# A change to a kernel

A Trainium2 kernel in Tile for eight cores. Each change is traced through the code before it is run; then its result is given, and at the end why.

## The inputs

From the reference program:

~~~python
kernel_name = 'mk_audio_tower_d1_tok_audfeat512_r4_164f15'
~~~

The reference program's inputs, by name, type and shape, before any split over the cores:

~~~text
x: bfloat16 [64, 512, 128]
L0_tok_W0: bfloat16 [128, 1024]
L0_tok_b0: bfloat16 [128]
L0_tok_pos0: bfloat16 [1, 127, 128]
L0_tok_W1: bfloat16 [128, 2048]
L0_tok_b1: bfloat16 [128]
L0_tok_pos1: bfloat16 [1, 63, 128]
L0_tok_W2: bfloat16 [128, 4096]
L0_tok_b2: bfloat16 [128]
L0_tok_pos2: bfloat16 [1, 31, 128]
L0_tok_scale_emb: bfloat16 [3, 128]
L0_attn_W_qkv: bfloat16 [128, 1536]
L0_attn_W_out: bfloat16 [512, 128]
L0_attn_b_out: bfloat16 [128]
L0_ffn_gate_w: bfloat16 [8, 128]
L0_ffn_gate_b: bfloat16 [8]
L0_ffn_sw1: bfloat16 [2, 512, 128]
L0_ffn_sb1: bfloat16 [2, 512]
L0_ffn_sw2: bfloat16 [2, 128, 512]
L0_ffn_sb2: bfloat16 [2, 128]
L0_ffn_rw1: bfloat16 [8, 512, 128]
L0_ffn_rb1: bfloat16 [8, 512]
L0_ffn_rw2: bfloat16 [8, 128, 512]
L0_ffn_rb2: bfloat16 [8, 128]
~~~

## The kernel

This version passes the check below.

~~~python
import numpy as np
import concourse.tile as tile
from concourse import mybir, bass
AX = ("core_a", "core_b", "hbm")
BF = mybir.dt.bfloat16
F32 = mybir.dt.float32
H16 = mybir.dt.float16
ALU = mybir.AluOpType
ACT = mybir.ActivationFunctionType
X = mybir.AxisListType.X
NT = 221
G = 4
GC = 2 * NT
SEG = [(0, 127, 4, 8), (127, 63, 8, 16), (190, 31, 16, 32)]
def input_shard_spec():
    return {"x": (AX, None, None)}
def kernel(tc, ins, outs):
    nc = tc.nc
    out = outs[0]
    PS = bass.MemoryType.PSUM
    from contextlib import ExitStack
    es = ExitStack()
    with es:
        cp = es.enter_context(tc.tile_pool(name="const", bufs=1))
        wk = es.enter_context(tc.tile_pool(name="work", bufs=2))
        zp = es.enter_context(tc.tile_pool(name="zp", bufs=2, space=PS))
        mp = es.enter_context(tc.tile_pool(name="mp", bufs=3, space=PS))
        rp = es.enter_context(tc.tile_pool(name="rp", bufs=1, space=PS))
        ident = nc.inline_tensor(np.eye(128, dtype=np.float32), name="ident_np")
        idb = cp.tile([128, 128], BF, name="idb")
        nc.gpsimd.dma_start(idb[:], ident[:])
        idh = cp.tile([128, 128], H16, name="idh")
        nc.vector.tensor_copy(idh[:], idb[:])
        k8 = np.arange(1, 9, dtype=np.float32)
        invk_np = nc.inline_tensor(np.tile(1.0 / k8, (128, 4)).astype(np.float32), name="invk_np")
        invk = cp.tile([128, 32], F32, name="invk")
        nc.gpsimd.dma_start(invk[:], invk_np[:])
        rst_np = nc.inline_tensor(np.tile((np.arange(8) != 0).astype(np.float32), (128, 4)), name="rst_np")
        rst = cp.tile([128, 32], F32, name="rst")
        nc.gpsimd.dma_start(rst[:], rst_np[:])
        def const(name, arr, dt):
            t = cp.tile(list(arr.shape), dt, name=name)
            src = nc.inline_tensor(np.ascontiguousarray(arr.astype(np.float32)), name=name + "_np")
            nc.gpsimd.dma_start(t[:], src[:])
            return t
        r128 = np.arange(128)
        tri = const("tri", r128[:, None] < r128[None, :], H16)
        iota16 = const("iota16", np.tile(np.arange(1, 17), (128, 1)), F32)
        hmask = const("hmask", -1.0 * ((r128[:, None] // 16) == (np.arange(512)[None, :] // 64)).reshape(128, 4, 128), F32)
        k16 = np.arange(16)
        invk16 = const("invk16", np.tile(1.0 / (k16 + 1), (128, 1)), F32)
        rst16 = const("rst16", np.tile(k16 != 0, (128, 1)), F32)
        ones128 = cp.tile([128, 128], H16, name="ones128")
        nc.vector.memset(ones128[:], 1.0)
        errA = cp.tile([128, 8, 16], F32, name="errA")
        errS = cp.tile([128, 8], F32, name="errS")
        c8b = [cp.tile([128, 2, 8, 8], F32, name=f"c8_{i}") for i in range(2)]
        ntb = [cp.tile([128, 2, 8], F32, name=f"nt_{i}") for i in range(2)]
        Pzb = [cp.tile([128, 2, 4, 64], H16, name=f"Pz_{i}") for i in range(2)]
        for i in range(2):
            nc.gpsimd.memset(c8b[i][:], 0.0)
            nc.gpsimd.memset(ntb[i][:], -1.0)
            nc.gpsimd.memset(Pzb[i][:], 0.0)
        ebase = cp.tile([128, 32], F32, name="ebase")
        nc.gpsimd.memset(ebase[:], float(np.e))
        mhalf = cp.tile([128, 4], F32, name="mhalf")
        nc.vector.memset(mhalf[:], -0.5)
        ones1 = cp.tile([1, 128], BF, name="ones1")
        nc.vector.memset(ones1[:], 1.0)
        xT = cp.tile([128, 1, 4096], BF, name="xT")
        WT = [cp.tile([128, 8 * 2 ** i, 128], BF, name=f"WT{i}") for i in range(3)]
        xf = ins["x"].rearrange("b t f -> (b t) f")
        nc.sync.dma_start_transpose(xT[:, :, 0:2048], xf[0:2048, :])
        for i in range(3):
            nc.sync.dma_start_transpose(WT[i][:], ins[f"L0_tok_W{i}"][:, :])
        xv = xT[:].rearrange("p o (b t) -> p (o b) t", t=512)
        posT = cp.tile([128, NT], F32, name="posT")
        for i, (o, n, s, T) in enumerate(SEG):
            pt = wk.tile([128, 128], BF, name="pt")
            nc.scalar.dma_start(pt[:n, :], ins[f"L0_tok_pos{i}"][0, :, :])
            bs = wk.tile([128, 2], BF, name="bs")
            nc.scalar.dma_start(bs[:, 0:1], ins[f"L0_tok_b{i}"][:].rearrange("(d o) -> d o", o=1))
            nc.scalar.dma_start(bs[:, 1:2], ins["L0_tok_scale_emb"][i, :].rearrange("(d o) -> d o", o=1))
            ps = mp.tile([128, 512], BF, name="mm")
            nc.tensor.transpose(ps[:, :n], pt[:n, :], idb[:n, :n])
            bsum = wk.tile([128, 1], F32, name="bsum")
            nc.vector.tensor_tensor(bsum[:], bs[:, 0:1], bs[:, 1:2], op=ALU.add)
            nc.vector.tensor_scalar(posT[:, o:o + n], ps[:, :n], bsum[:], None, op0=ALU.add)
        wqkv = cp.tile([128, 1536], BF, name="wqkv")
        nc.scalar.dma_start(wqkv[:], ins["L0_attn_W_qkv"][:, :])
        wout = cp.tile([128, 4, 128], BF, name="wout")
        nc.scalar.dma_start(wout[:], ins["L0_attn_W_out"].rearrange("(c p) d -> p c d", p=128))
        bout = cp.tile([128, 128], BF, name="bout")
        nc.scalar.dma_start(bout[:], ins["L0_attn_b_out"].rearrange("(o d) -> o d", o=1).to_broadcast([128, 128]))
        hT = cp.tile([128, G, 512], H16, name="hT")
        nc.vector.memset(hT[:, :, GC:], 0.0)
        NA = 4
        Abuf = [cp.tile([128, 8, 256], H16, name=f"A{i}") for i in range(NA)]
        for a in Abuf:
            nc.gpsimd.memset(a[:], 0.0)
        hTok = cp.tile([128, G, 4, 128], H16, name="hTok")
        h2 = cp.tile([128, G, 4, 128], F32, name="h2")
        fin = cp.tile([128, G, 512], BF, name="fin")
        every = cp.tile([128, G, 8, 512], BF, name="every")
        W1T = cp.tile([128, 10, 512], BF, name="W1T")
        W2T = cp.tile([128, 4, 10, 128], BF, name="W2T")
        b1T = cp.tile([128, 40], F32, name="b1T")
        gwT = cp.tile([128, 8], BF, name="gwT")
        gb = cp.tile([128, 8], BF, name="gb")
        sb2 = cp.tile([2, 128], BF, name="sb2")
        ones2 = cp.tile([2, 128], BF, name="ones2")
        rb2 = cp.tile([8, 128], BF, name="rb2")
        def load_ffn():
            nc.sync.dma_start_transpose(W1T[:, 0:2, :].rearrange("p e f -> p (e f)").unsqueeze(1), ins["L0_ffn_sw1"].rearrange("e f d -> (e f) d"))
            nc.sync.dma_start_transpose(W1T[:, 2:10, :].rearrange("p e f -> p (e f)").unsqueeze(1), ins["L0_ffn_rw1"].rearrange("e f d -> (e f) d"))
            nc.sync.dma_start_transpose(W2T[:, :, 0:2, :].rearrange("p c e d -> p c (e d)"), ins["L0_ffn_sw2"].rearrange("e d f -> (e d) f"))
            nc.sync.dma_start_transpose(W2T[:, :, 2:10, :].rearrange("p c e d -> p c (e d)"), ins["L0_ffn_rw2"].rearrange("e d f -> (e d) f"))
            b1n = cp.tile([40, 128], BF, name="b1n")
            nc.scalar.dma_start(b1n[0:8, :], ins["L0_ffn_sb1"].rearrange("e (c p) -> (e c) p", p=128))
            nc.scalar.dma_start(b1n[8:40, :], ins["L0_ffn_rb1"].rearrange("e (c p) -> (e c) p", p=128))
            ps = mp.tile([128, 512], BF, name="mm")
            nc.tensor.transpose(ps[:, :40], b1n[:], idb[:40, :40])
            nc.vector.tensor_copy(b1T[:], ps[:, :40])
            gwn = cp.tile([8, 128], BF, name="gwn")
            nc.scalar.dma_start(gwn[:], ins["L0_ffn_gate_w"][:, :])
            ps = mp.tile([128, 512], BF, name="mm")
            nc.tensor.transpose(ps[:, :8], gwn[:], idb[:8, :8])
            nc.vector.tensor_copy(gwT[:], ps[:, :8])
            nc.scalar.dma_start(gb[:], ins["L0_ffn_gate_b"].rearrange("(o d) -> o d", o=1).to_broadcast([128, 8]))
            nc.scalar.dma_start(sb2[:], ins["L0_ffn_sb2"][:, :])
            nc.vector.memset(ones2[:], 1.0)
            nc.scalar.dma_start(rb2[:], ins["L0_ffn_rb2"][:, :])
        def embed(H):
            for i, (o, n, s, T) in enumerate(SEG):
                ps = mp.tile([128, 512], F32, name="mm")
                for t in range(T):
                    nc.tensor.matmul(ps[:, :4 * n].rearrange("p (b n) -> p b n", b=4), WT[i][:, t, :],
                                     xv[:, 4 * H:4 * H + 4, t:t + s * (n - 1) + 1:s], start=t == 0, stop=t == T - 1)
                for g in range(2):
                    ov = hT[:, 2 * H + g, :GC].rearrange("p (b n) -> p b n", b=2)[:, :, o:o + n]
                    iv = ps[:, 2 * g * n:2 * (g + 1) * n].rearrange("p (b n) -> p b n", b=2)
                    pv = posT[:, o:o + n].unsqueeze(1).to_broadcast([128, 2, n])
                    nc.vector.tensor_tensor(ov, iv, pv, op=ALU.add)
                yield
        def layernorm(src, dst, tag):
            st = wk.tile([128, 4, 6], F32, name="st" + tag)
            mv = wk.tile([128, 4, 2], F32, name="mv" + tag)
            for c in range(4):
                nc.vector.bn_stats(st[:, c, :], src[:, c, :])
            for c in range(4):
                nc.vector.bn_aggr(mv[:, c, :], st[:, c, :])
            rs = wk.tile([128, 4], F32, name="rs" + tag)
            nc.gpsimd.tensor_scalar(rs[:], mv[:, :, 1], 1e-5, None, op0=ALU.add)
            nc.gpsimd.tensor_tensor(rs[:], rs[:], mhalf[:], op=ALU.pow)
            yield
            for c in range(4):
                nc.vector.tensor_scalar(dst[:, c, :], src[:, c, :], mv[:, c, 0:1], rs[:, c:c + 1], op0=ALU.subtract, op1=ALU.mult)
        qkv = {}
        OTs = {}
        ATd = {}
        IM = (128, NT - 128)
        xnTs = {}
        def preA(g):
            if g == 0:
                pt = mp.tile([128, 512], H16, name="mm")
                for c in range(4):
                    nc.tensor.transpose(pt[:, c * 128:(c + 1) * 128], hT[:, g, c * 128:(c + 1) * 128], idh[:])
                nc.scalar.copy(hTok[:, g].rearrange("p c d -> p (c d)"), pt[:])
            else:
                nc.sync.dma_start_transpose(hTok[:, g], hT[:, g, :])
            yield
            xn = wk.tile([128, 4, 128], H16, name="xn")
            yield from layernorm(hTok[:, g], xn[:], "1")
            nc.gpsimd.tensor_tensor(h2[:, g], hTok[:, g], bout[:].unsqueeze(1).to_broadcast([128, 4, 128]), op=ALU.add)
            xnT = wk.tile([128, 512], H16, name="xnT")
            xnTs[g] = xnT
            if g == 0:
                pt = mp.tile([128, 512], H16, name="mm")
                for c in range(4):
                    nc.tensor.transpose(pt[:, c * 128:(c + 1) * 128], xn[:, c, :], idh[:])
                    nc.scalar.copy(xnT[:, c * 128:(c + 1) * 128], pt[:, c * 128:(c + 1) * 128])
            else:
                for c in range(4):
                    nc.sync.dma_start_transpose(xnT[:, c * 128:(c + 1) * 128].unsqueeze(1), xn[:, c, :])
            yield
        def preB(g):
            xnT = xnTs[g]
            qk = wk.tile([128, 8, GC], H16, name="qk")
            v = wk.tile([128, 2, 2, 512], H16, name="v")
            qkv[g] = (qk, v)
            for c in (0, 4, 1, 5, 2, 6, 3, 7):
                ps = mp.tile([128, 512], F32, name="mm")
                nc.tensor.matmul(ps[:, :GC], wqkv[:, c * 128:(c + 1) * 128], xnT[:, :GC], start=True, stop=True)
                nc.scalar.activation(qk[:, c, :], ps[:, :GC], ACT.Copy, scale=0.125 if c < 4 else 1.0)
                if c in (5, 7):
                    yield
            for b in range(2):
                for jc in range(2):
                    jn = IM[jc]
                    ps = mp.tile([128, 512], F32, name="mm")
                    nc.tensor.matmul(ps[:jn, :], xnT[:, b * NT + jc * 128:b * NT + jc * 128 + jn], wqkv[:, 1024:1536], start=True, stop=True)
                    nc.scalar.activation(v[:jn, b, jc, :], ps[:jn, :], ACT.Copy)
                yield
        def s1(B):
            g, b = divmod(B, 2)
            qk, v = qkv[g]
            A2 = [Abuf[(2 * B + it) % NA] for it in range(2)]
            c8 = c8b[B % 2]
            nt = ntb[B % 2]
            for it in range(2):
                im = IM[it]
                A = A2[it]
                for quad in range(2):
                    z = zp.tile([128, 2, 512], F32, name="z")
                    for hp in range(2):
                        for par in range(2):
                            c = quad * 2 + hp
                            nc.tensor.matmul(z[:im, par, hp * NT:(hp + 1) * NT],
                                             qk[par * 64:par * 64 + 64, c, b * NT + it * 128:b * NT + it * 128 + im],
                                             qk[par * 64:par * 64 + 64, 4 + c, b * NT:(b + 1) * NT], start=True, stop=True)
                    for hp in range(2):
                        for par in range(2):
                            hh = quad * 4 + hp * 2 + par
                            nc.vector.max(c8[:im, it, hh, :], z[:im, par, hp * NT:(hp + 1) * NT])
                    yield
                    q4 = slice(quad * 4, quad * 4 + 4)
                    cs = wk.tile([128, 4, 8], F32, name="cs")
                    csf = cs[:im].rearrange("p a b -> p (a b)")
                    nc.vector.tensor_tensor_scan(csf, rst[:im], c8[:im, it, q4, :].rearrange("p a b -> p (a b)"), 0.0, op0=ALU.mult, op1=ALU.add)
                    nc.vector.scalar_tensor_tensor(csf, csf, -1.0, invk[:im], op0=ALU.add, op1=ALU.mult)
                    nc.vector.tensor_reduce(nt[:im, it, q4], cs[:im], axis=X, op=ALU.max, negate=True)
                    for hp in range(2):
                        for par in range(2):
                            hh = quad * 4 + hp * 2 + par
                            nc.scalar.activation(A[:im, hh, :NT], z[:im, par, hp * NT:(hp + 1) * NT], ACT.Relu, bias=nt[:im, it, hh:hh + 1])
                    yield
                AT = wk.tile([128, 16, 128], H16, name="AT", bufs=4)
                ir = 128 if it == 0 else 96
                nc.sync.dma_start_transpose(AT[:, :, :ir], A[:ir].rearrange("p h j -> p (h j)"))
                ATd.setdefault(B, []).append(AT)
        def s2(B):
            g, b = divmod(B, 2)
            qk, v = qkv[g]
            A2 = [Abuf[(2 * B + it) % NA] for it in range(2)]
            c8 = c8b[B % 2]
            nt = ntb[B % 2]
            Pz = Pzb[B % 2]
            fl = wk.tile([128, 2, 8], H16, name="fl")
            nc.vector.scalar_tensor_tensor(fl[:], c8[:, :, :, 7], -1.0, nt[:], op0=ALU.mult, op1=ALU.is_lt)
            pr_ = mp.tile([128, 512], F32, name="mm")
            nc.tensor.matmul(pr_[:, 0:8], tri[:], fl[:, 0, :], start=True, stop=True)
            nc.tensor.matmul(pr_[:, 8:16], tri[:], fl[:, 1, :], start=True, stop=False)
            nc.tensor.matmul(pr_[:, 8:16], ones128[:], fl[:, 0, :], start=False, stop=True)
            sid = errA[:, B]
            nc.vector.scalar_tensor_tensor(sid, pr_[:, 0:16], 1.0, fl[:].rearrange("p a b -> p (a b)"), op0=ALU.add, op1=ALU.mult)
            diag = Pz[:].rearrange("p i b x -> p (i b) x")
            dg = bass.AP(diag.tensor, diag.offset, [diag.ap[0], [64, 8], [48, 2], [1, 16]])
            Pc = wk.tile([128, 16, 16], H16, name="Pc")
            nc.vector.tensor_tensor(Pc[:], iota16[:].unsqueeze(1).to_broadcast([128, 16, 16]), sid.unsqueeze(2).to_broadcast([128, 16, 16]), op=ALU.is_equal)
            nc.gpsimd.tensor_copy(dg, Pc[:].rearrange("p (a b) x -> p a b x", b=2))
            yield
            R = rp.tile([128, 512], F32, name="R")
            for it in range(2):
                for par in range(2):
                    for blk in range(4):
                        nc.tensor.matmul(R[blk * 32:blk * 32 + 32, :NT], Pz[:IM[it], it, blk, par * 32:par * 32 + 32], A2[it][:IM[it], blk * 2 + par, :NT],
                                         start=(it == 0 and par == 0), stop=(it == 1 and par == 1), skip_group_check=True, tile_position=(0, blk * 32))
            pT = mp.tile([128, 512], H16, name="mm")
            for it in range(2):
                nc.tensor.transpose(pT[:, it * 128:(it + 1) * 128], Pc[:, it * 8:(it + 1) * 8, :].rearrange("p h x -> p (h x)"), idh[:])
            PT = wk.tile([128, 256], H16, name="PT")
            nc.scalar.copy(PT[:], pT[:, :256])
            yield
            c16 = wk.tile([128, 16], F32, name="c16")
            z2 = wk.tile([128, NT], F32, name="z2")
            nc.vector.max(c16[:, 0:8], R[:, :NT])
            nc.vector.match_replace(z2[:], c16[:, 0:8], R[:, :NT], -1e30)
            nc.vector.max(c16[:, 8:16], z2[:])
            cs2 = wk.tile([128, 16], F32, name="cs2")
            nc.vector.tensor_tensor_scan(cs2[:], rst16[:], c16[:], 0.0, op0=ALU.mult, op1=ALU.add)
            nc.vector.scalar_tensor_tensor(cs2[:], cs2[:], -1.0, invk16[:], op0=ALU.add, op1=ALU.mult)
            delta = wk.tile([128, 1], F32, name="delta")
            nc.vector.tensor_reduce(delta[:], cs2[:], axis=X, op=ALU.max)
            nc.vector.tensor_scalar(delta[:], delta[:], 0.0, None, op0=ALU.max)
            nc.gpsimd.tensor_tensor(errS[:, B:B + 1], c16[:, 15:16], delta[:], op=ALU.subtract)
            Rm = wk.tile([128, 256], H16, name="Rm")
            nc.vector.tensor_scalar(Rm[:, :NT], R[:, :NT], delta[:], None, op0=ALU.min)
            yield
            pR = mp.tile([128, 512], H16, name="mm")
            for jc in range(2):
                nc.tensor.transpose(pR[:IM[jc], jc * 128:(jc + 1) * 128], Rm[:, jc * 128:jc * 128 + IM[jc]], idh[:])
            RT = wk.tile([128, 256], H16, name="RT")
            nc.scalar.copy(RT[:, :128], pR[:, :128])
            nc.scalar.copy(RT[:IM[1], 128:], pR[:IM[1], 128:256])
            yield
            pO = mp.tile([128, 512], F32, name="mm")
            for jc in range(2):
                for blk in range(4):
                    nc.tensor.matmul(pO[blk * 32:blk * 32 + 32, :128], RT[:IM[jc], jc * 128 + blk * 32:jc * 128 + blk * 32 + 32], v[:IM[jc], b, jc, blk * 128:(blk + 1) * 128],
                                     start=jc == 0, stop=jc == 1, skip_group_check=True, tile_position=(0, blk * 32))
            Ou = wk.tile([128, 128], F32, name="Ou")
            nc.scalar.copy(Ou[:], pO[:, :128])
            yield
            Oc = wk.tile([128, 4, 128], H16, name="Oc")
            nc.gpsimd.tensor_tensor(Oc[:], Ou[:].unsqueeze(1).to_broadcast([128, 4, 128]), hmask[:], op=ALU.mult)
            yield
            ATs = ATd[B]
            if b == 0:
                OTs[g] = wk.tile([128, 4, GC], H16, name="OT")
            OT = OTs[g]
            for p2 in range(2):
                ps = mp.tile([128, 512], F32, name="mm")
                for pp in range(2):
                    pr = p2 * 2 + pp
                    nc.tensor.matmul(ps[:, pp * NT:(pp + 1) * NT], Oc[:, pr, :], PT[:, :NT], start=True, stop=False, skip_group_check=True)
                    for it in range(2):
                        im = IM[it]
                        for jc in range(2):
                            jn = IM[jc]
                            for par in range(2):
                                h = pr * 2 + par
                                nc.tensor.matmul(ps[par * 64:par * 64 + 64, pp * NT + it * 128:pp * NT + it * 128 + im],
                                                 v[:jn, b, jc, h * 64:(h + 1) * 64], ATs[it][:jn, h * 2 + jc, :im],
                                                 start=False, stop=jc == 1, skip_group_check=True)
                nc.vector.tensor_copy(OT[:, p2 * 2:p2 * 2 + 2, b * NT:(b + 1) * NT], ps[:, :2 * NT].rearrange("p (a n) -> p a n", a=2))
                yield
            if b == 1:
                ps = mp.tile([128, 512], F32, name="mm")
                for c in range(4):
                    cm = 128 if c < 3 else GC - 384
                    for k in range(4):
                        nc.tensor.matmul(ps[:cm, c * 128:(c + 1) * 128], OT[:, k, c * 128:c * 128 + cm], wout[:, k, :], start=k == 0, stop=k == 3)
                nc.vector.tensor_tensor(h2[:, g, 0:3], ps[:, :384].rearrange("p (c d) -> p c d", d=128), h2[:, g, 0:3], op=ALU.add)
                nc.vector.tensor_tensor(h2[:58, g, 3], ps[:58, 384:], h2[:58, g, 3], op=ALU.add)
                yield
        def ffn(g):
            xn = wk.tile([128, 4, 128], H16, name="xn2")
            yield from layernorm(h2[:, g], xn[:], "2")
            yield
            pt = mp.tile([128, 512], H16, name="mm")
            for c in range(4):
                nc.tensor.transpose(pt[:, c * 128:(c + 1) * 128], xn[:, c, :], idh[:])
            xT2 = wk.tile([128, 512], H16, name="xT2")
            nc.vector.tensor_copy(xT2[:], pt[:])
            yield
            pg = mp.tile([128, 512], F32, name="mm")
            for c in range(4):
                nc.tensor.matmul(pg[:, c * 8:(c + 1) * 8], xT2[:, c * 128:(c + 1) * 128], gwT[:], start=True, stop=True)
            lg = wk.tile([128, 4, 8], F32, name="lg")
            nc.vector.tensor_tensor(lg[:], pg[:, :32].rearrange("p (c e) -> p c e", e=8), gb[:].unsqueeze(1).to_broadcast([128, 4, 8]), op=ALU.add)
            m8 = wk.tile([128, 4, 8], F32, name="m8")
            for c in range(4):
                nc.vector.max(m8[:, c, :], lg[:, c, :])
            ex = wk.tile([128, 4, 8], F32, name="ex")
            nc.vector.tensor_tensor(ex[:], lg[:], m8[:, :, 0:1].to_broadcast([128, 4, 8]), op=ALU.subtract)
            nc.scalar.activation(ex[:], ex[:], ACT.Tanh, scale=0.5)
            yield
            den = wk.tile([128, 4, 8], F32, name="den")
            nc.vector.tensor_scalar(den[:], ex[:], -1.0, 1.0, op0=ALU.mult, op1=ALU.add)
            nc.vector.reciprocal(den[:], den[:])
            nc.vector.scalar_tensor_tensor(ex[:], ex[:], 1.0, den[:], op0=ALU.add, op1=ALU.mult)
            sm = wk.tile([128, 4], F32, name="sm")
            nc.vector.tensor_reduce(sm[:], ex[:], axis=X, op=ALU.add)
            nc.vector.reciprocal(sm[:], sm[:])
            mk = wk.tile([128, 4, 8], F32, name="mk")
            nc.vector.tensor_tensor(mk[:], lg[:], m8[:, :, 1:2].to_broadcast([128, 4, 8]), op=ALU.is_ge)
            nc.vector.tensor_tensor(ex[:], ex[:], mk[:], op=ALU.mult)
            cwt = wk.tile([128, 4, 8], F32, name="cwt")
            nc.vector.tensor_tensor(cwt[:], ex[:], sm[:].unsqueeze(2).to_broadcast([128, 4, 8]), op=ALU.mult)
            cwb = wk.tile([128, 4, 8], BF, name="cwb")
            nc.vector.tensor_copy(cwb[:], cwt[:])
            yield
            pcw = mp.tile([128, 512], BF, name="mm")
            for c in range(4):
                nc.tensor.transpose(pcw[:8, c * 128:(c + 1) * 128], cwb[:, c, :], idb[:])
            cwT = wk.tile([8, 512], BF, name="cwT")
            nc.vector.tensor_copy(cwT[:], pcw[:8, :])
            yield
            acc = wk.tile([128, 4, 128], F32, name="acc")
            hrs = {}
            for e in range(10):
                hr = wk.tile([128, 4, GC], H16, name="hr", bufs=3)
                for c in range(4):
                    ps = mp.tile([128, 512], F32, name="mm")
                    nc.tensor.matmul(ps[:, :GC], W1T[:, e, c * 128:(c + 1) * 128], xT2[:, :GC], start=True, stop=True)
                    nc.scalar.activation(hr[:, c, :], ps[:, :GC], ACT.Gelu, bias=b1T[:, e * 4 + c:e * 4 + c + 1])
                hrs[e] = hr
                yield
                if e == 0:
                    continue
                ps = mp.tile([128, 512], F32, name="mm")
                for c in range(4):
                    cm = 128 if c < 3 else GC - 384
                    es_ = [0, 1] if e == 1 else [e]
                    first = True
                    if e == 1:
                        nc.tensor.matmul(ps[:cm, c * 128:(c + 1) * 128], ones2[:, :cm], sb2[:], start=True, stop=False)
                        nc.tensor.matmul(ps[:cm, c * 128:(c + 1) * 128], cwT[:, c * 128:c * 128 + cm], rb2[:], start=False, stop=False)
                        first = False
                    for ee in es_:
                        for k in range(4):
                            nc.tensor.matmul(ps[:cm, c * 128:(c + 1) * 128], hrs[ee][:, k, c * 128:c * 128 + cm], W2T[:, k, ee, :], start=first, stop=(ee == es_[-1] and k == 3))
                            first = False
                if e == 1:
                    nc.vector.tensor_tensor(acc[:, 0:3], ps[:, :384].rearrange("p (c d) -> p c d", d=128), h2[:, g, 0:3], op=ALU.add)
                    nc.vector.tensor_tensor(acc[:58, 3], ps[:58, 384:], h2[:58, g, 3], op=ALU.add)
                else:
                    for c in range(4):
                        cm = 128 if c < 3 else GC - 384
                        dst = acc[:cm, c, :] if e < 9 else fin[:cm, g, c * 128:(c + 1) * 128]
                        nc.vector.scalar_tensor_tensor(dst, ps[:cm, c * 128:(c + 1) * 128], cwt[:cm, c, e - 2:e - 1], acc[:cm, c, :], op0=ALU.mult, op1=ALU.add)
        nc.gpsimd.memset(fin[:, :, 384:], 0.0)
        def run(*gens):
            gens = [list_steps(x) for x in gens]
            pos = [0.0] * len(gens)
            live = [True] * len(gens)
            while any(live):
                k = min((i for i in range(len(gens)) if live[i]), key=lambda i: pos[i])
                try:
                    next(gens[k][0])
                    pos[k] += 1.0 / gens[k][1]
                except StopIteration:
                    live[k] = False
        def list_steps(x):
            return x
        def take(it, n):
            for _ in range(n):
                try:
                    yield next(it)
                except StopIteration:
                    return
        NH = 6
        run((embed(0), 3))
        run((preA(0), 3))
        nc.sync.dma_start_transpose(xT[:, :, 2048:], xf[2048:, :])
        run((preB(0), 4))
        load_ffn()
        F = {}
        body = []
        for k in range(10):
            jobs = []
            if k < 8:
                jobs.append((s1(k), 8))
            if 1 <= k < 9:
                jobs.append((s2(k - 1), 10 + (k % 2 == 0)))
            if k == 0:
                def both():
                    yield from preA(1)
                    yield from embed(1)
                jobs.append((both(), 6))
            if k % 2 == 0 and 2 <= k <= 4:
                jobs.append((preA((k + 2) // 2), 3))
            if k % 2 == 1 and k < 7:
                jobs.append((preB((k + 1) // 2), 4))
            if k % 2 == 1 and k >= 3:
                f = (k - 3) // 2
                F[f] = ffn(f)
                jobs.append((take(F[f], NH), NH))
            f = (k - 4) // 2
            if k >= 4:
                jobs.append((take(F[f], 5 + k % 2), 5 + k % 2))
            run(*jobs)
        for f in F.values():
            run((f, 11))
        ov = out.rearrange("(r b) t d -> r (b t) d", r=8)
        for g in range(G):
            with tc.collective(replica_groups=[list(range(8))], shared_outs=[every[:, g]], sems=1) as cc:
                inc = cc.remote_dma_broadcast_einops(every[:, g], fin[:, g], remote_sem=cc.sems[0], repeat="R p f -> S p R f")
                cc.wait_inc(cc.sems[0], inc, acquire=[every[:, g]])
            for c in range(4):
                cm = 128 if c < 3 else GC - 384
                r0 = g * GC + c * 128
                eng = nc.sync if c % 2 == 0 else nc.scalar
                eng.dma_start(ov[:, r0:r0 + cm, :].rearrange("r p d -> p r d"), every[:cm, g, :, c * 128:(c + 1) * 128])
~~~

## The check

Each version is built for the chip and then run in the instruction-level simulator with its race detector on. The run must end, and the outputs must be finite and agree with the reference within bounds. A version can fail by a data race, a semaphore race, a deadlock, NaN or inf, wrong values, a read of memory that it has not written, or a refusal by the build. The simulator fills memory that was never written with NaN and refuses most reads of bytes that still belong to an earlier tile. Tile gives a tile its slot at its first write; tiles of one tag take their slots in the order in which the code first writes them, while other ready work may be reordered; a deadlock over slots is found when the kernel is built. The race detector takes semaphore waits and drains, with what follows from them, as order. Queue order serves between TensorE's matmuls and transposes, except in the row-tile case below; on another engine it does not order a compute instruction's write after an earlier compute instruction's read, whatever the distance. It also counts as data races, when nothing orders them, two engines on one PSUM bank and 32-partition quadrant, reads included; two matmuls from different row tiles of one tiling mode into one bank and quadrant; and two Pool instructions in which different Q7 cores both read or both write the same 16 partitions, the cores being counted from each operand's start partition. A wait on an engine's compute instruction covers its earlier compute instructions. Most reads of SBUF or PSUM bytes last written under another tensor's name are refused, padding included.

## Change 1, to the kernel above

~~~diff
--- before.py
+++ after.py
@@ -188,56 +188,64 @@
             qk = wk.tile([128, 8, GC], H16, name="qk")
             v = wk.tile([128, 2, 2, 512], H16, name="v")
             qkv[g] = (qk, v)
-            for c in (0, 4, 1, 5, 2, 6, 3, 7):
-                ps = mp.tile([128, 512], F32, name="mm")
-                nc.tensor.matmul(ps[:, :GC], wqkv[:, c * 128:(c + 1) * 128], xnT[:, :GC], start=True, stop=True)
-                nc.scalar.activation(qk[:, c, :], ps[:, :GC], ACT.Copy, scale=0.125 if c < 4 else 1.0)
-                if c in (5, 7):
-                    yield
-            for b in range(2):
-                for jc in range(2):
-                    jn = IM[jc]
+            work = [("q", c, 0) for c in (0, 4, 1, 5, 2, 6, 3, 7)] + [("v", b, jc) for b in range(2) for jc in range(2)]
+            for i in range(0, 12, 2):
+                for kind, c, jc in work[i:i + 2]:
                     ps = mp.tile([128, 512], F32, name="mm")
-                    nc.tensor.matmul(ps[:jn, :], xnT[:, b * NT + jc * 128:b * NT + jc * 128 + jn], wqkv[:, 1024:1536], start=True, stop=True)
-                    nc.scalar.activation(v[:jn, b, jc, :], ps[:jn, :], ACT.Copy)
-                yield
-        def s1(B):
-            g, b = divmod(B, 2)
-            qk, v = qkv[g]
-            A2 = [Abuf[(2 * B + it) % NA] for it in range(2)]
-            c8 = c8b[B % 2]
-            nt = ntb[B % 2]
-            for it in range(2):
+                    if kind == "q":
+                        nc.tensor.matmul(ps[:, :GC], wqkv[:, c * 128:(c + 1) * 128], xnT[:, :GC], start=True, stop=True)
+                        nc.scalar.activation(qk[:, c, :], ps[:, :GC], ACT.Copy, scale=0.125 if c < 4 else 1.0)
+                    else:
+                        nc.tensor.matmul(ps[:IM[jc], :], xnT[:, c * NT + jc * 128:c * NT + jc * 128 + IM[jc]], wqkv[:, 1024:1536], start=True, stop=True)
+                        nc.scalar.activation(v[:IM[jc], c, jc, :], ps[:IM[jc], :], ACT.Copy)
+                yield
+        def s1all():
+            zs = {}
+            def zmm(q):
+                B, r = divmod(q, 4)
+                it, quad = divmod(r, 2)
+                g, b = divmod(B, 2)
+                qk = qkv[g][0]
                 im = IM[it]
-                A = A2[it]
-                for quad in range(2):
-                    z = zp.tile([128, 2, 512], F32, name="z")
-                    for hp in range(2):
-                        for par in range(2):
-                            c = quad * 2 + hp
-                            nc.tensor.matmul(z[:im, par, hp * NT:(hp + 1) * NT],
-                                             qk[par * 64:par * 64 + 64, c, b * NT + it * 128:b * NT + it * 128 + im],
-                                             qk[par * 64:par * 64 + 64, 4 + c, b * NT:(b + 1) * NT], start=True, stop=True)
-                    for hp in range(2):
-                        for par in range(2):
-                            hh = quad * 4 + hp * 2 + par
-                            nc.vector.max(c8[:im, it, hh, :], z[:im, par, hp * NT:(hp + 1) * NT])
-                    yield
-                    q4 = slice(quad * 4, quad * 4 + 4)
-                    cs = wk.tile([128, 4, 8], F32, name="cs")
-                    csf = cs[:im].rearrange("p a b -> p (a b)")
-                    nc.vector.tensor_tensor_scan(csf, rst[:im], c8[:im, it, q4, :].rearrange("p a b -> p (a b)"), 0.0, op0=ALU.mult, op1=ALU.add)
-                    nc.vector.scalar_tensor_tensor(csf, csf, -1.0, invk[:im], op0=ALU.add, op1=ALU.mult)
-                    nc.vector.tensor_reduce(nt[:im, it, q4], cs[:im], axis=X, op=ALU.max, negate=True)
-                    for hp in range(2):
-                        for par in range(2):
-                            hh = quad * 4 + hp * 2 + par
-                            nc.scalar.activation(A[:im, hh, :NT], z[:im, par, hp * NT:(hp + 1) * NT], ACT.Relu, bias=nt[:im, it, hh:hh + 1])
-                    yield
-                AT = wk.tile([128, 16, 128], H16, name="AT", bufs=4)
-                ir = 128 if it == 0 else 96
-                nc.sync.dma_start_transpose(AT[:, :, :ir], A[:ir].rearrange("p h j -> p (h j)"))
-                ATd.setdefault(B, []).append(AT)
+                z = zp.tile([128, 2, 512], F32, name="z")
+                zs[q] = z
+                for hp in range(2):
+                    for par in range(2):
+                        c = quad * 2 + hp
+                        nc.tensor.matmul(z[:im, par, hp * NT:(hp + 1) * NT],
+                                         qk[par * 64:par * 64 + 64, c, b * NT + it * 128:b * NT + it * 128 + im],
+                                         qk[par * 64:par * 64 + 64, 4 + c, b * NT:(b + 1) * NT], start=True, stop=True)
+            zmm(0)
+            for q in range(32):
+                B, r = divmod(q, 4)
+                it, quad = divmod(r, 2)
+                im = IM[it]
+                A = Abuf[(2 * B + it) % NA]
+                c8 = c8b[B % 2]
+                nt = ntb[B % 2]
+                z = zs.pop(q)
+                if q < 31:
+                    zmm(q + 1)
+                for hp in range(2):
+                    for par in range(2):
+                        nc.vector.max(c8[:im, it, quad * 4 + hp * 2 + par, :], z[:im, par, hp * NT:(hp + 1) * NT])
+                q4 = slice(quad * 4, quad * 4 + 4)
+                cs = wk.tile([128, 4, 8], F32, name="cs")
+                csf = cs[:im].rearrange("p a b -> p (a b)")
+                nc.vector.tensor_tensor_scan(csf, rst[:im], c8[:im, it, q4, :].rearrange("p a b -> p (a b)"), 0.0, op0=ALU.mult, op1=ALU.add)
+                nc.vector.scalar_tensor_tensor(csf, csf, -1.0, invk[:im], op0=ALU.add, op1=ALU.mult)
+                nc.vector.tensor_reduce(nt[:im, it, q4], cs[:im], axis=X, op=ALU.max, negate=True)
+                yield
+                for hp in range(2):
+                    for par in range(2):
+                        hh = quad * 4 + hp * 2 + par
+                        nc.scalar.activation(A[:im, hh, :NT], z[:im, par, hp * NT:(hp + 1) * NT], ACT.Relu, bias=nt[:im, it, hh:hh + 1])
+                if quad == 1:
+                    AT = wk.tile([128, 16, 128], H16, name="AT", bufs=4)
+                    ir = 128 if it == 0 else 96
+                    nc.sync.dma_start_transpose(AT[:, :, :ir], A[:ir].rearrange("p h j -> p (h j)"))
+                    ATd.setdefault(B, []).append(AT)
+                yield
         def s2(B):
             g, b = divmod(B, 2)
             qk, v = qkv[g]
@@ -247,10 +255,11 @@
             Pz = Pzb[B % 2]
             fl = wk.tile([128, 2, 8], H16, name="fl")
             nc.vector.scalar_tensor_tensor(fl[:], c8[:, :, :, 7], -1.0, nt[:], op0=ALU.mult, op1=ALU.is_lt)
-            pr_ = mp.tile([128, 512], F32, name="mm")
+            pr_ = rp.tile([128, 512], F32, name="r")
             nc.tensor.matmul(pr_[:, 0:8], tri[:], fl[:, 0, :], start=True, stop=True)
             nc.tensor.matmul(pr_[:, 8:16], tri[:], fl[:, 1, :], start=True, stop=False)
             nc.tensor.matmul(pr_[:, 8:16], ones128[:], fl[:, 0, :], start=False, stop=True)
+            yield
             sid = errA[:, B]
             nc.vector.scalar_tensor_tensor(sid, pr_[:, 0:16], 1.0, fl[:].rearrange("p a b -> p (a b)"), op0=ALU.add, op1=ALU.mult)
             diag = Pz[:].rearrange("p i b x -> p (i b) x")
@@ -259,23 +268,25 @@
             nc.vector.tensor_tensor(Pc[:], iota16[:].unsqueeze(1).to_broadcast([128, 16, 16]), sid.unsqueeze(2).to_broadcast([128, 16, 16]), op=ALU.is_equal)
             nc.gpsimd.tensor_copy(dg, Pc[:].rearrange("p (a b) x -> p a b x", b=2))
             yield
-            R = rp.tile([128, 512], F32, name="R")
+            pT = rp.tile([128, 512], H16, name="r")
+            for it in range(2):
+                nc.tensor.transpose(pT[:, it * 128:(it + 1) * 128], Pc[:, it * 8:(it + 1) * 8, :].rearrange("p h x -> p (h x)"), idh[:])
+            yield
+            PT = wk.tile([128, 256], H16, name="PT")
+            nc.scalar.copy(PT[:], pT[:, :256])
+            R = rp.tile([128, 512], F32, name="r")
             for it in range(2):
                 for par in range(2):
                     for blk in range(4):
                         nc.tensor.matmul(R[blk * 32:blk * 32 + 32, :NT], Pz[:IM[it], it, blk, par * 32:par * 32 + 32], A2[it][:IM[it], blk * 2 + par, :NT],
                                          start=(it == 0 and par == 0), stop=(it == 1 and par == 1), skip_group_check=True, tile_position=(0, blk * 32))
-            pT = mp.tile([128, 512], H16, name="mm")
-            for it in range(2):
-                nc.tensor.transpose(pT[:, it * 128:(it + 1) * 128], Pc[:, it * 8:(it + 1) * 8, :].rearrange("p h x -> p (h x)"), idh[:])
-            PT = wk.tile([128, 256], H16, name="PT")
-            nc.scalar.copy(PT[:], pT[:, :256])
             yield
             c16 = wk.tile([128, 16], F32, name="c16")
             z2 = wk.tile([128, NT], F32, name="z2")
             nc.vector.max(c16[:, 0:8], R[:, :NT])
             nc.vector.match_replace(z2[:], c16[:, 0:8], R[:, :NT], -1e30)
             nc.vector.max(c16[:, 8:16], z2[:])
+            yield
             cs2 = wk.tile([128, 16], F32, name="cs2")
             nc.vector.tensor_tensor_scan(cs2[:], rst16[:], c16[:], 0.0, op0=ALU.mult, op1=ALU.add)
             nc.vector.scalar_tensor_tensor(cs2[:], cs2[:], -1.0, invk16[:], op0=ALU.add, op1=ALU.mult)
@@ -286,21 +297,22 @@
             Rm = wk.tile([128, 256], H16, name="Rm")
             nc.vector.tensor_scalar(Rm[:, :NT], R[:, :NT], delta[:], None, op0=ALU.min)
             yield
-            pR = mp.tile([128, 512], H16, name="mm")
+            pR = rp.tile([128, 512], H16, name="r")
             for jc in range(2):
                 nc.tensor.transpose(pR[:IM[jc], jc * 128:(jc + 1) * 128], Rm[:, jc * 128:jc * 128 + IM[jc]], idh[:])
+            yield
             RT = wk.tile([128, 256], H16, name="RT")
             nc.scalar.copy(RT[:, :128], pR[:, :128])
             nc.scalar.copy(RT[:IM[1], 128:], pR[:IM[1], 128:256])
             yield
-            pO = mp.tile([128, 512], F32, name="mm")
+            pO = rp.tile([128, 512], F32, name="r")
             for jc in range(2):
                 for blk in range(4):
                     nc.tensor.matmul(pO[blk * 32:blk * 32 + 32, :128], RT[:IM[jc], jc * 128 + blk * 32:jc * 128 + blk * 32 + 32], v[:IM[jc], b, jc, blk * 128:(blk + 1) * 128],
                                      start=jc == 0, stop=jc == 1, skip_group_check=True, tile_position=(0, blk * 32))
+            yield
             Ou = wk.tile([128, 128], F32, name="Ou")
             nc.scalar.copy(Ou[:], pO[:, :128])
-            yield
             Oc = wk.tile([128, 4, 128], H16, name="Oc")
             nc.gpsimd.tensor_tensor(Oc[:], Ou[:].unsqueeze(1).to_broadcast([128, 4, 128]), hmask[:], op=ALU.mult)
             yield
@@ -309,7 +321,7 @@
                 OTs[g] = wk.tile([128, 4, GC], H16, name="OT")
             OT = OTs[g]
             for p2 in range(2):
-                ps = mp.tile([128, 512], F32, name="mm")
+                ps = rp.tile([128, 512], F32, name="r")
                 for pp in range(2):
                     pr = p2 * 2 + pp
                     nc.tensor.matmul(ps[:, pp * NT:(pp + 1) * NT], Oc[:, pr, :], PT[:, :NT], start=True, stop=False, skip_group_check=True)
@@ -322,30 +334,33 @@
                                 nc.tensor.matmul(ps[par * 64:par * 64 + 64, pp * NT + it * 128:pp * NT + it * 128 + im],
                                                  v[:jn, b, jc, h * 64:(h + 1) * 64], ATs[it][:jn, h * 2 + jc, :im],
                                                  start=False, stop=jc == 1, skip_group_check=True)
+                yield
                 nc.vector.tensor_copy(OT[:, p2 * 2:p2 * 2 + 2, b * NT:(b + 1) * NT], ps[:, :2 * NT].rearrange("p (a n) -> p a n", a=2))
-                yield
             if b == 1:
-                ps = mp.tile([128, 512], F32, name="mm")
+                ps = rp.tile([128, 512], F32, name="r")
                 for c in range(4):
                     cm = 128 if c < 3 else GC - 384
                     for k in range(4):
                         nc.tensor.matmul(ps[:cm, c * 128:(c + 1) * 128], OT[:, k, c * 128:c * 128 + cm], wout[:, k, :], start=k == 0, stop=k == 3)
+                yield
                 nc.vector.tensor_tensor(h2[:, g, 0:3], ps[:, :384].rearrange("p (c d) -> p c d", d=128), h2[:, g, 0:3], op=ALU.add)
                 nc.vector.tensor_tensor(h2[:58, g, 3], ps[:58, 384:], h2[:58, g, 3], op=ALU.add)
-                yield
-        def ffn(g):
+        heads = {}
+        def head(g):
             xn = wk.tile([128, 4, 128], H16, name="xn2")
             yield from layernorm(h2[:, g], xn[:], "2")
             yield
             pt = mp.tile([128, 512], H16, name="mm")
             for c in range(4):
                 nc.tensor.transpose(pt[:, c * 128:(c + 1) * 128], xn[:, c, :], idh[:])
+            yield
             xT2 = wk.tile([128, 512], H16, name="xT2")
             nc.vector.tensor_copy(xT2[:], pt[:])
             yield
             pg = mp.tile([128, 512], F32, name="mm")
             for c in range(4):
                 nc.tensor.matmul(pg[:, c * 8:(c + 1) * 8], xT2[:, c * 128:(c + 1) * 128], gwT[:], start=True, stop=True)
+            yield
             lg = wk.tile([128, 4, 8], F32, name="lg")
             nc.vector.tensor_tensor(lg[:], pg[:, :32].rearrange("p (c e) -> p c e", e=8), gb[:].unsqueeze(1).to_broadcast([128, 4, 8]), op=ALU.add)
             m8 = wk.tile([128, 4, 8], F32, name="m8")
@@ -373,34 +388,38 @@
             pcw = mp.tile([128, 512], BF, name="mm")
             for c in range(4):
                 nc.tensor.transpose(pcw[:8, c * 128:(c + 1) * 128], cwb[:, c, :], idb[:])
+            yield
             cwT = wk.tile([8, 512], BF, name="cwT")
             nc.vector.tensor_copy(cwT[:], pcw[:8, :])
-            yield
+            heads[g] = (xT2, cwt, cwT)
+            yield
+        def body(g, wide=False):
+            xT2, cwt, cwT = heads[g]
             acc = wk.tile([128, 4, 128], F32, name="acc")
             hrs = {}
-            for e in range(10):
-                hr = wk.tile([128, 4, GC], H16, name="hr", bufs=3)
-                for c in range(4):
+            pend = []
+            def w1(e, half):
+                if half == 0:
+                    hrs[e] = wk.tile([128, 4, GC], H16, name="hr", bufs=3)
+                hr = hrs[e]
+                for c in (2 * half, 2 * half + 1):
                     ps = mp.tile([128, 512], F32, name="mm")
                     nc.tensor.matmul(ps[:, :GC], W1T[:, e, c * 128:(c + 1) * 128], xT2[:, :GC], start=True, stop=True)
                     nc.scalar.activation(hr[:, c, :], ps[:, :GC], ACT.Gelu, bias=b1T[:, e * 4 + c:e * 4 + c + 1])
-                hrs[e] = hr
-                yield
-                if e == 0:
-                    continue
-                ps = mp.tile([128, 512], F32, name="mm")
-                for c in range(4):
+            def w2(ps, es_, cs):
+                for c in cs:
                     cm = 128 if c < 3 else GC - 384
-                    es_ = [0, 1] if e == 1 else [e]
+                    o = ps[:cm, c * 128:(c + 1) * 128]
                     first = True
-                    if e == 1:
-                        nc.tensor.matmul(ps[:cm, c * 128:(c + 1) * 128], ones2[:, :cm], sb2[:], start=True, stop=False)
-                        nc.tensor.matmul(ps[:cm, c * 128:(c + 1) * 128], cwT[:, c * 128:c * 128 + cm], rb2[:], start=False, stop=False)
+                    if es_[0] == 0:
+                        nc.tensor.matmul(o, ones2[:, :cm], sb2[:], start=True, stop=False)
+                        nc.tensor.matmul(o, cwT[:, c * 128:c * 128 + cm], rb2[:], start=False, stop=False)
                         first = False
                     for ee in es_:
                         for k in range(4):
-                            nc.tensor.matmul(ps[:cm, c * 128:(c + 1) * 128], hrs[ee][:, k, c * 128:c * 128 + cm], W2T[:, k, ee, :], start=first, stop=(ee == es_[-1] and k == 3))
+                            nc.tensor.matmul(o, hrs[ee][:, k, c * 128:c * 128 + cm], W2T[:, k, ee, :], start=first, stop=(ee == es_[-1] and k == 3))
                             first = False
+            def comb(ps, e):
                 if e == 1:
                     nc.vector.tensor_tensor(acc[:, 0:3], ps[:, :384].rearrange("p (c d) -> p c d", d=128), h2[:, g, 0:3], op=ALU.add)
                     nc.vector.tensor_tensor(acc[:58, 3], ps[:58, 384:], h2[:58, g, 3], op=ALU.add)
@@ -409,6 +428,20 @@
                         cm = 128 if c < 3 else GC - 384
                         dst = acc[:cm, c, :] if e < 9 else fin[:cm, g, c * 128:(c + 1) * 128]
                         nc.vector.scalar_tensor_tensor(dst, ps[:cm, c * 128:(c + 1) * 128], cwt[:cm, c, e - 2:e - 1], acc[:cm, c, :], op0=ALU.mult, op1=ALU.add)
+            ps = None
+            for e in range(11):
+                if ps is not None:
+                    comb(ps, e - 2)
+                    ps = None
+                if e < 10:
+                    w1(e, 0)
+                    yield
+                    w1(e, 1)
+                if e >= 2:
+                    ps = (rp if wide else mp).tile([128, 512], F32, name="r" if wide else "mm")
+                    w2(ps, [0, 1] if e == 2 else [e - 1], range(4))
+                yield
+            comb(ps, 9)
         nc.gpsimd.memset(fin[:, :, 384:], 0.0)
         def run(*gens):
             gens = [list_steps(x) for x in gens]
@@ -429,39 +462,38 @@
                     yield next(it)
                 except StopIteration:
                     return
-        NH = 6
         run((embed(0), 3))
         run((preA(0), 3))
         nc.sync.dma_start_transpose(xT[:, :, 2048:], xf[2048:, :])
-        run((preB(0), 4))
+        run((preB(0), 7))
         load_ffn()
-        F = {}
-        body = []
-        for k in range(10):
-            jobs = []
-            if k < 8:
-                jobs.append((s1(k), 8))
-            if 1 <= k < 9:
-                jobs.append((s2(k - 1), 10 + (k % 2 == 0)))
-            if k == 0:
-                def both():
-                    yield from preA(1)
-                    yield from embed(1)
-                jobs.append((both(), 6))
-            if k % 2 == 0 and 2 <= k <= 4:
-                jobs.append((preA((k + 2) // 2), 3))
-            if k % 2 == 1 and k < 7:
-                jobs.append((preB((k + 1) // 2), 4))
-            if k % 2 == 1 and k >= 3:
-                f = (k - 3) // 2
-                F[f] = ffn(f)
-                jobs.append((take(F[f], NH), NH))
-            f = (k - 4) // 2
-            if k >= 4:
-                jobs.append((take(F[f], 5 + k % 2), 5 + k % 2))
-            run(*jobs)
-        for f in F.values():
-            run((f, 11))
+        def both():
+            yield from preA(1)
+            yield from embed(1)
+        with tc.manual_schedule(engines={mybir.EngineType.PE, mybir.EngineType.DVE, mybir.EngineType.Activation}):
+            S1 = s1all()
+            F = {}
+            for k in range(10):
+                jobs = []
+                if k < 8:
+                    jobs.append((take(S1, 8), 8))
+                if 1 <= k < 9:
+                    jobs.append((s2(k - 1), 14 + (k % 2 == 0)))
+                if k == 0:
+                    jobs.append((both(), 6))
+                if k % 2 == 0 and 2 <= k <= 4:
+                    jobs.append((preA((k + 2) // 2), 3))
+                if k % 2 == 1 and k < 7:
+                    jobs.append((preB((k + 1) // 2), 9))
+                if k % 2 == 1 and k >= 3:
+                    jobs.append((head((k - 3) // 2), 9))
+                if k >= 4:
+                    f = (k - 4) // 2
+                    if f not in F:
+                        F[f] = body(f)
+                    jobs.append((take(F[f], 11 + k % 2), 11 + k % 2))
+                run(*jobs)
+            run((body(3, True), 21))
         ov = out.rearrange("(r b) t d -> r (b t) d", r=8)
         for g in range(G):
             with tc.collective(replica_groups=[list(range(8))], shared_outs=[every[:, g]], sems=1) as cc:
~~~

### Trace

**Step 1. The diff in order.**
- `preB`: twelve work items in six steps of two. It touches tag "mm" in `mp`, plus `qk` and `v`.
- `s1` becomes one generator, `s1all`, over q = 0..31. The z matmuls are issued one q ahead, in `zp` tag "z".
- `s2`: every PSUM tile moves to `rp` tag "r" (`bufs=1`). The `pT` transposes move ahead of `R`, and there are more yields.
- `ffn` is split into `head` and `body`. PSUM reads move behind yields, and W2 of an expert lags its W1 by one trip. With `wide`, the W2 tile uses "r".
- Driver: `tc.manual_schedule` over PE, DVE and Activation, with new step weights and `body(3, True)` at the end.

**Step 2. PSUM space.** `zp` holds two tiles of 2×512 fp32, which is 4 banks. `mp` has 3 and `rp` has 1, since tag "R" is gone and only "r" remains. The total is 8 banks, exactly what a partition has. SBUF tags and sizes do not grow.

**Step 3. preB indices.** Trips: i=0 gives q0,q4; i=2 gives q1,q5; i=6 gives q3,q7; i=8 gives v(0,0),v(0,1); i=10 gives v(1,0),v(1,1). In the v branch `c` is the old `b`: `xnT[:, c * NT + jc * 128:...]` and `v[:IM[jc], c, jc, :]` match the old operands. All twelve items are covered.

**Step 4. Does the lookahead read `qk` before it is written?** At q=7, `zmm(8)` has B=2, g=1 and reads chunks 0,4,1,5 of `qkv[1]`. A program-earlier read would see an unwritten tile or raise a missing key. Each q yields twice, so `take(S1, 8)` covers q=4..7 at k=1, and q=7 begins on the seventh call, at position 6/8 = 0.75. `preB(1)` has weight 9, so its six steps run at 0, 1/9, ... 5/9 = 0.56, all before 0.75. The same holds for `zmm(16)` at k=3 and `zmm(24)` at k=5. `zmm(4)` stays in g=0. At q=31, `if q < 31` stops it. The line `jobs.append((preB((k + 1) // 2), 9))` closes this.

**Step 5. z slots.** z0 is written; at q=0 z1 is written, then the maxima and the Relu read z0. At q=1, `zmm(2)` needs z0's slot, and the last Relu on z0 is earlier in program order. A middle trip: `zmm(17)` at q=16 takes z15's slot, whose readers ended in trip 15. Two slots suffice, and DVE and PE work on different banks.

**Step 6. Can c8, nt, A or AT be overwritten early?** Only z is ahead; c8 and nt writes stay in trip q. At k=3, q=12..15 writes `c8b[1]` while `s2(2)` reads `c8b[0]`. `Abuf` indices are 6%4=2 and 3 for B=3, against 0 and 1 for B=2. AT has four slots, two for B and two for B-1, and `s2(B-1)` ends in its own `run`. A[:96] rows 93..95 remain from the memset. No conflict arises.

**Step 7. The single "r" bank under in-order engines.** A cycle would need a tile first written before the last reader of its predecessor in program order. The sequence is:
- `pr_` write, then `sid` read, then `pT` write.
- `PT` copy, then `R`.
- Two maxima, match_replace and `Rm` on R, then `pR`.
- Two RT copies, then `pO`.
- `Ou` copy, then ps for p2=0, its OT copy, ps for p2=1, its OT copy.
- For b=1 the output projection, then the two `h2` additions.

Every reader precedes the next write. Only one `s2` runs per k, and it is not inside `take`, so its tail after the last yield also runs. `body(3, True)` begins after k=9, beyond `s2(7)` at k=8. Within it `comb(ps, e - 2)` precedes the new tile. No cycle is present.

**Step 8. The three "mm" slots.** Now tiles live across yields: one in `head` (pt, pg or pcw) and one in `body` (ps). The worst case is k=5, with `preB(3)`, `head(1)` and `body(0)`. preB and `w1` each finish a tile's matmul and activation before the next tile. Live tiles are therefore at most 1+1+1 = 3. At k=4 body stops after 11 yields, possibly holding one tile into k=5, which is the same one counted. Would strict rotation deadlock? Tile takes slots from a free pool rather than by rotation, so the slot freed by preB's activation can serve again while the other two stay held. Program order on the three engines is feasible.

**Step 9. body's expert sequence.** e=0: w1(0). e=1: w1(1), no W2. e=2: w1(2), then w2 on [0,1] with the bias matmuls. e=3: `comb(ps, 1)` initialises acc, then w1(3) and w2 [2]. e=4: comb 2 uses `cwt` column 0. e=10: comb 8, w2 [9], then final `comb(ps, 9)` writes `fin`. `hr` has three slots: w1(3) takes hr0's slot after w2 at e=2 read it; w1(4) takes hr1's, also read at e=2. Values match the old order.

**Step 10. Does every body finish?** Yields: 2×10+1 = 21, and the 22nd call runs the final comb. The allowances are 11+12 = 23. F[0] covers k=4,5, F[1] k=6,7, F[2] k=8,9. `body(3, True)` runs to its end.

**Step 11. heads and their tiles.** `head(g)` runs at k=2g+3, after `s2(2g+1)` at k=2g+2 completes h2. `body(g)` starts a k later, so `heads[g]` exists. xT2, cwt and cwT have two slots: `head(2)` at k=7 reuses group 0's, whose body ended in k=5; `head(3)` at k=9 reuses group 1's, ended at k=7.

**Step 12. qk, v and xnT slots.** `preB(2)` at k=3 takes group 0's slots: qk last read at `zmm(7)` in k=1, v at `s2(1)` in k=2. `preB(3)` at k=5 takes group 1's: last read at k=3 and k=4. `preA(3)` at k=4 reuses group 1's xnT, read at k=1.

**Step 13. Races and operand rules.** Waits are still generated by Tile from accesses. z's two row halves go to separate banks through `par`. In w2, K=2 and K=8 matmuls precede K=128 ones in the same order as before, then into "mm". R and pO use column positions with row position 0. PSUM stays off Pool: `Oc` reads `Ou` in SBUF. Transposes write fp16 to fp16 tiles. The body of `manual_schedule` is not printed, and its acceptance of these engines cannot be checked here.

**Step 14. Weighing.** No fault is found. The riskiest new access is `zmm(8)` on the next group's `qk`, closed by preB's weight of 9 against S1's 8. Next comes the three-slot "mm" budget, exactly full at k=5 and k=7-like stretches, and closed by free-pool allocation. The forecast is a pass, with residual risk in a slot deadlock under the fixed order.

Verdict before the run: it passes the check (chance of passing: 82 in 100).

### Result

The version passed the check.

## Why change 1 passed

A near version deadlocked:

~~~text
concourse.bass_interp.DeadlockException: Deadlock detected!
Tile mm_1685 (needed by I-1686, InstMatmult from kernel.py::412) is waiting for a slot of tag 'mm' (without tag= or offset=, a tile's tag is its name) of pool 'mp' (bufs=3); all of that tag's slots are held by mm_1630, mm_1667, mm_1669.
If the tiles on a line above must be live at the same time, raise bufs= for their tag or give some of them another tag.
Core 0, ins I-1687, InstActivation from kernel.py::413 deadlocked waiting for instruction I-1686, InstMatmult from kernel.py::412 to complete in instruction I-1687
[cut]
~~~

From that version to this one (the hunks that bear on the fault; one other is left out):

~~~diff
--- before.py
+++ after.py
@@ -191,18 +191,13 @@
             work = [("q", c, 0) for c in (0, 4, 1, 5, 2, 6, 3, 7)] + [("v", b, jc) for b in range(2) for jc in range(2)]
             for i in range(0, 12, 2):
-                pss = []
                 for kind, c, jc in work[i:i + 2]:
                     ps = mp.tile([128, 512], F32, name="mm")
-                    pss.append(ps)
                     if kind == "q":
                         nc.tensor.matmul(ps[:, :GC], wqkv[:, c * 128:(c + 1) * 128], xnT[:, :GC], start=True, stop=True)
+                        nc.scalar.activation(qk[:, c, :], ps[:, :GC], ACT.Copy, scale=0.125 if c < 4 else 1.0)
                     else:
                         nc.tensor.matmul(ps[:IM[jc], :], xnT[:, c * NT + jc * 128:c * NT + jc * 128 + IM[jc]], wqkv[:, 1024:1536], start=True, stop=True)
-                yield
-                for ps, (kind, c, jc) in zip(pss, work[i:i + 2]):
-                    if kind == "q":
-                        nc.scalar.activation(qk[:, c, :], ps[:, :GC], ACT.Copy, scale=0.125 if c < 4 else 1.0)
-                    else:
                         nc.scalar.activation(v[:IM[jc], c, jc, :], ps[:IM[jc], :], ACT.Copy)
+                yield
         def s1all():
             zs = {}
@@ -434,17 +429,18 @@
                         dst = acc[:cm, c, :] if e < 9 else fin[:cm, g, c * 128:(c + 1) * 128]
                         nc.vector.scalar_tensor_tensor(dst, ps[:cm, c * 128:(c + 1) * 128], cwt[:cm, c, e - 2:e - 1], acc[:cm, c, :], op0=ALU.mult, op1=ALU.add)
+            ps = None
             for e in range(11):
-                ps = None
+                if ps is not None:
+                    comb(ps, e - 2)
+                    ps = None
+                if e < 10:
+                    w1(e, 0)
+                    yield
+                    w1(e, 1)
                 if e >= 2:
                     ps = (rp if wide else mp).tile([128, 512], F32, name="r" if wide else "mm")
-                es_ = [0, 1] if e == 2 else [e - 1]
-                for half in range(2):
-                    if e < 10:
-                        w1(e, half)
-                    if e >= 2:
-                        w2(ps, es_, (2 * half, 2 * half + 1))
-                    yield
-                if e >= 2:
-                    comb(ps, e - 1)
+                    w2(ps, [0, 1] if e == 2 else [e - 1], range(4))
+                yield
+            comb(ps, 9)
         nc.gpsimd.memset(fin[:, :, 384:], 0.0)
         def run(*gens):
~~~

The tightest place is tag "mm" of `mp`, with `bufs=3`, at k=5, where `preB(3)`, `head(1)` and `body(0)` interleave. The new `manual_schedule` lists PE, DVE and Activation. The result fits program order being kept there, but its source is not printed. A tile whose reader stands after a `yield` then keeps its slot while other generators write theirs.

`head` carries one tile over a yield (`pt`, `pg` or `pcw`) and `body` carries `ps` until `comb(ps, e - 2)`. `preB` puts its `nc.scalar.activation(...)` straight after each matmul, so it carries none. In `body`, `comb` and `ps = None` come before `w1(e, 0)`, so `w1` runs with no W2 tile held. The peak is two carried tiles plus one short-lived one, which is three.

The near version carried a pair in `preB` (`pss`) and kept `ps` across both yields of an expert, until `comb(ps, e - 1)`. Those are three carried tiles without `head`'s, so they fill `bufs=3`, and `w1(e, 1)` asked for a fourth while `ps` was held. Its message shows a matmul and its activation (I-1686, I-1687) waiting, with all three slots held. Counted back from line 434 of the second hunk, kernel.py::412 and 413 are `w1`'s matmul and Gelu. The numbers of mm_1667 and mm_1669 differ by two, which fits `preB`'s pair (a tile and a matmul each), and mm_1630 fits `ps`. In program order the activations that release the pair, and the `comb` that releases `ps`, stand behind the blocked `w1`. The deciding rule comes from the message (all slots of a tag held) and the code's order.

On a chip. No chip run of this version is shown, and a pass in the simulator leaves that open.

The trace in hindsight. The forecast was right, and step 8 decided it with the count 1+1+1 at k=5.

False steps:
- Step 7, "Two maxima, match_replace and `Rm` on R": one maximum reads R; the second reads `z2`.
- Step 8, "possibly holding one tile into k=5": the 11th yield falls in trip e=5 after `comb` and `ps = None`, so no tile is held.
- Step 13, "Transposes write fp16 to fp16 tiles": `pcw` is a BF tile fed from BF `cwb`.
- Step 14, "exactly full at k=5 and k=7-like stretches": `preB` needs `k < 7`, so k=7 carries at most two, `head`'s and `body`'s.

Step 13 rested on the left-out source of `manual_schedule`; the pass settles that the builder accepts it. It also settles step 8's slot doubt.

To carry over. When a change fixes engine order and moves PSUM reads behind yields, count per tag, at the busiest interleaving, the tiles carried over a yield plus the one being written, and compare with `bufs`.
